# A change to a kernel

A Trainium2 kernel in raw Bass. Each change is traced through the code before it is run; then its result is given, and at the end why.

## The inputs

From the reference program:

~~~python
kernel_name = 'mk_xattn_ffn_d1_seqx_r8_073fe8'
~~~

The reference program's inputs, by name, type and shape:

~~~text
x: float32 [8, 128, 256]
ctx_512: float32 [8, 128, 64]
L0_xattn_Wq: float32 [256, 256]
L0_xattn_Wkv_expand: float32 [512, 64]
L0_xattn_Wout: float32 [256, 256]
L0_ffn_gate_weight: float32 [8, 256]
L0_ffn_gate_lora_A: float32 [16, 256]
L0_ffn_gate_lora_B: float32 [8, 16]
L0_ffn_gate_up_proj: float32 [8, 256, 256]
L0_ffn_down_proj: float32 [8, 128, 256]
L0_ffn_gup_lora_A: float32 [8, 16, 256]
L0_ffn_gup_lora_B: float32 [8, 256, 16]
L0_ffn_down_lora_A: float32 [8, 16, 128]
L0_ffn_down_lora_B: float32 [8, 256, 16]
~~~

## The kernel

This version passes the check below. Parts that the changes do not touch are left out, as marked.

~~~python
import concourse.bass as bass
# ... lines 2 to 7 stand in the diff
ALU = mybir.AluOpType
ACT = mybir.ActivationFunctionType
AX = mybir.AxisListType
def cross_attention_moe_kernel(nc, x, ctx_kv, Wq, Wkv, Wout, gate_w, gate_A, gate_B,
                               gate_up, down, gup_A, gup_B, down_A, down_B, out):
    P = 128
    B, S, H = x.shape
    L = ctx_kv.shape[2]
    HD = 16
    NH = H // HD
    E = gate_w.shape[0]
    R = gate_A.shape[0]
    I = down.shape[1]
    HC = H // P
    NT = B
    GT = 4
    NP = NT // 2
    PN = 2 * P
    NC = NH // 4
# ... lines 27 to 30 left out
    MASKED = -2.0 ** 127
# ... lines 32 to 38 stand in the diff
    SPARE = (7, 1)
# ... lines 40 to 45 stand in the diff
            return ctx.enter_context(nc.sbuf_tensor(name, shape, dt))
        def sem(name):
            return ctx.enter_context(nc.semaphore(name))
# ... lines 49 to 57 stand in the diff
        wkv_d = sb("wkv_d", [P, 2 * H])
        woT = sb("woT", [P, HC, H])
# ... lines 60 to 62 left out
        upB = sb("upB", [P, HC, E, 32])
        dnB = sb("dnB", [P, HC, E, 32])
# ... lines 65 to 70 stand in the diff
        ident = sb("ident", [P, P])
# ... lines 72 to 75 left out
        zero_col = sb("zero_col", [P, 1])
# ... lines 77 to 85 left out
        oT_sb = sb("oT_sb", [P, 4, P])
# ... lines 87 to 104 stand in the diff
        chosen = sb("chosen", [P, NT, E], BF16)
        ahead = [sb(f"ahead{g}", [P, len(GROUP[g]) + 1, E], BF16) for g in range(2)]
        tri = sb("tri", [P, P], BF16)
        ones = sb("ones", [P, P], BF16)
        slot = sb("slot", [P, NT, E])
        both = sb("both", [P, 2, NT])
        slot_sum = sb("slot_sum", [P, NT])
        index = sb("index", [P, 2, NT], U32)
        lsub = sb("lsub", [P, NT, E])
        lexp = sb("lexp", [P, NT, E])
        picked = sb("picked", [P, 2, NT, E])
# ... lines 116 to 118 left out
        wts = sb("wts", [P, 2, NT])
# ... lines 120 to 137 left out
        with ExitStack() as early:
            def sbe(name, shape, dt=F32):
                return early.enter_context(nc.sbuf_tensor(name, shape, dt))
            xhat = sbe("xhat", [P, 4, H])
# ... lines 142 to 149 stand in the diff
            q_f = sbe("q_f", [P, NC, NT * P])
# ... lines 151 to 156 stand in the diff
        X_BANK = lambda p: bank[(1, 4, 4, 7)[p]]
# ... lines 158 to 160 left out
        V_BANK = lambda g, k: bank[(4, 6)[k] if g else 6 + k]
# ... lines 162 to 172 stand in the diff
                c, j = divmod(n, 4)
                return w_up[:, c, j:E:4, :]
            return w_dn[:, n % 4:E:4, :]
# ... lines 176 to 182 stand in the diff
            if name not in made:
                made[name] = sem(name)
            return made[name]
# ... lines 186 to 189 left out
        out_v = out.rearrange("b s h -> s b h")
# ... lines 191 to 193 left out
        def _(sp):
# ... lines 195 to 211 left out
            sp.dma_start(gb_raw[:, :], gate_B).then_inc(ld["gate"], 16)
            sp.dma_start(gw_raw[:, :], gate_w).then_inc(ld["gate"], 16)
# ... lines 214 to 250 stand in the diff
            step = [0]
            def link(ins):
                step[0] += 1
                ins.then_inc(S_("pool_chain"), 1)
                pool.wait_ge(S_("pool_chain"), step[0])
# ... lines 256 to 304 left out
            for k in range(2):
                pool.iota(xrow1[:, :, k, H:H + 1].bitcast(I32), pattern=[[P, len(GROUP[1])], [0, 1]], base=TILES[1] * P + k * ROWS[1],
# ... lines 307 to 318 stand in the diff
                                            bounds_check=E * ROWS[g] - 1).then_inc(S_(f"x_scattered{g}"), 16)
            def gather_back(b):
                if b == 0:
                    pool.wait_ge(S_("y_stored"), 16 * TILES[0])
                    pool.wait_ge(S_("pv_done"), NT)
                for k in range(2):
                    pool.indirect_dma_start(yg[:, k, b, :], None, xs[0], bass.IndirectOffsetOnAxis(ap=index[:, k, b:b + 1], axis=0),
                                            bounds_check=E * ROWS[0] - 1).then_inc(y_back[b], 16)
            def scatter_tile(n):
# ... lines 328 to 334 stand in the diff
                j = T_ORDER[c]
# ... lines 336 to 338 left out
            for b in range(NT):
# ... lines 340 to 342 left out
                mask_chunk(b, 1)
# ... lines 344 to 365 stand in the diff
                act.activation(out_, in_, ACT.Copy, scale=scale).then_inc(S_(done), 1)
            act.dma_start(wkv_raw[:, :, :], wkv_v).then_inc(ld["wkv"], 16)
            act.dma_start(ctx_sb[:, 0:GT, :], ctx_v[:, 0:GT, :]).then_inc(ld["ctx0"], 16)
# ... lines 369 to 395 left out
            def values(g):
                act.wait_ge(S_("v_ones"), 1)
                for k in range(2):
# ... lines 399 to 407 stand in the diff
                w = (H, XW)[g]
                act.dma_start(rows, blank[:, None, 0:w].to_broadcast([P, hi - lo, w])).then_inc(S_(f"filled{g}"), 16)
# ... lines 410 to 426 left out
            def o_T_copy(b):
                act.wait_ge(S_("o_T"), b + 1)
                if b:
                    act.wait_ge(S_("o_out"), b)
                copy(o_T[:, :, :].rearrange("p a n -> p (a n)"), OT_BANK(b), "o_T_copied")
            def x2T_copy(t):
                act.wait_ge(S_("x2_T"), t + 1)
                copy(x2T[:, t, :, :], X2_BANK(t), "x2T_copied")
# ... lines 435 to 440 left out
            def x2_again(t):
                normalised(t, xrow1[:, t - GROUP[1][0], 1, 0:H], "x2hat_again")
            def x_copy(n):
# ... lines 444 to 450 stand in the diff
                    act.wait_ge(S_("gated_ready"), n - 1)
# ... lines 452 to 458 stand in the diff
            wq_copy()
# ... lines 460 to 473 left out
            for b in range(NT):
# ... lines 475 to 490 left out
                if b == 2:
                    input_copy(3)
# ... lines 493 to 499 stand in the diff
# ... lines 500 to 503 left out
                if b == GT:
# ... lines 505 to 550 stand in the diff
            def link(ins):
                step[0] += 1
                ins.then_inc(S_("dve_chain"), 1)
                dve.wait_ge(S_("dve_chain"), step[0])
# ... lines 555 to 604 left out
            def softmax_divide(b):
                dve.wait_ge(S_("on_ready"), b + 1)
                if b:
                    dve.wait_ge(S_("o_T"), b)
                dve.reciprocal(r_den[:, :, :], on[:, :, :, HD]).then_inc(S_("r_den_ready"), 1)
                dve.wait_ge(S_("r_den_ready"), b + 1)
                dve.tensor_tensor(o_heads, on[:, :, :, 0:HD], r_den[:, :, :, None].to_broadcast([P, 2, NH // 2, HD]), ALU.mult)\
                    .then_inc(S_("o_nat_ready"), 1)
            def residual(b):
                dve.wait_ge(S_("o_out"), b + 1)
                dve.tensor_tensor(x_sb[:, b, :], bank[7][:, 0:H], x_sb[:, b, :], ALU.add).then_inc(S_("x1_ready"), 1)
            def second_stats(b):
                dve.wait_ge(S_("x1_ready"), b + 1)
                norm_stats(1, b, "mv2_ready")
            def choose(r):
                ts = ROUTED[r]
                lo, hi, n = ts[0], ts[-1] + 1, len(ts)
# ... lines 622 to 624 left out
# ... lines 625 to 636 stand in the diff
                    j = t - GROUP[g][0]
                    ins = dve.tensor_tensor(ahead[g][:, j + 1, :], ahead[g][:, j, :], chosen[:, t, :], ALU.add)
                    if t == ts[-1]:
                        ins.then_inc(S_("chosen_ready"), 1)
                    else:
                        link(ins)
            def slots(r):
                ts = ROUTED[r]
# ... lines 645 to 651 stand in the diff
                dve.wait_ge(S_("slot_max"), r + 1)
                link(dve.tensor_tensor(both[:, 1, lo:hi], slot_sum[:, lo:hi], both[:, 0, lo:hi], ALU.subtract))
# ... lines 654 to 660 stand in the diff
# ... lines 661 to 672 left out
                dve.tensor_scalar(row_x[g][:, :], row_y[g][:, :], float(E * ROWS[g] + (SPARE[g] - 1) * P), None, ALU.min).then_inc(S_("tiles_mapped"), 1)
            def less_max(lo, hi):
# ... lines 675 to 684 stand in the diff
                for k in range(2):
                    link(dve.tensor_tensor(picked[:, k, lo:hi, :], picked[:, k, lo:hi, :], lexp[:, lo:hi, :], ALU.mult))
                link(dve.reduce_sum(e_two[:, :, lo:hi], picked[:, :, lo:hi, :], AX.X))
                link(dve.tensor_tensor(e_sum[:, lo:hi], e_two[:, 0, lo:hi], e_two[:, 1, lo:hi], ALU.add))
                link(dve.reciprocal(e_inv[:, lo:hi], e_sum[:, lo:hi]))
# ... lines 690 to 697 stand in the diff
                                         op0=ALU.mult, op1=ALU.add).then_inc(S_("out_ready"), 1)
            def gate(n):
                dve.wait_ge(S_("silu_ready"), n + 1)
                if n >= 2:
                    dve.wait_ge(S_("hT_ready"), n - 1)
                dve.tensor_tensor(h_f[:, n % 2, :], bank[2 + n % 2][:, I:2 * I], silu[:, n % 2, :], ALU.mult)\
# ... lines 704 to 712 stand in the diff
                    dve.wait_ge(S_("down_ready"), n - 1)
                dve.tensor_copy(hT[:, n % 2, :], bank[4][:, 0:P]).then_inc(S_("hT_copied"), 1)
            dve.memset(zero_col[:, :], 0.0).then_inc(S_("masks_made"), 1)
# ... lines 716 to 742 left out
            for b in range(NT):
# ... lines 744 to 751 left out
# ... lines 752 to 763 stand in the diff
# ... lines 764 to 774 left out
# ... lines 775 to 815 stand in the diff
        def _(pe):
            def products(out_, pairs, done=None, start=True, stop=True, **kw):
                for i, (a, m) in enumerate(pairs):
                    last = pe.matmul(out_, a, m, start=start and i == 0, stop=stop and i == len(pairs) - 1, **kw)
                if done:
                    last.then_inc(S_(done), 1)
# ... lines 822 to 969 left out
            def on_T(b):
# ... lines 971 to 973 left out
                else:
                    pe.wait_ge(S_("o_nat_ready"), b)
# ... lines 976 to 982 stand in the diff
            def o_T_(b):
                pe.wait_ge(S_("o_nat_ready"), b + 1)
# ... lines 985 to 992 stand in the diff
                    last = pe.transpose(OT_BANK(b)[:, ic * P:(ic + 1) * P],
                                        o_nat[:, :, :].rearrange("p h d -> p (h d)")[:, ic * P:(ic + 1) * P], ident[:, :])
                last.then_inc(S_("o_T"), 1)
            def out_proj(b):
                pe.wait_ge(S_("o_T_copied"), b + 1)
                if b:
                    pe.wait_ge(S_("x1_ready"), b)
                else:
                    pe.wait_ge(S_("xT_ready"), NP)
                products(bank[7][:, 0:H], [(o_T[:, ic, :], woT[:, ic, :]) for ic in range(HC)], "o_out")
            def x2_T(t):
                pe.wait_ge(S_("x2hat_ready"), t + 1)
                if t:
                    pe.wait_ge(S_("x2T_copied"), t)
                if t == GT - 1:
# ... lines 1008 to 1017 stand in the diff
                last.then_inc(S_("x2_T"), 1)
            def values(b):
                pe.wait_ge(S_("probs_ready"), NC * (b + 1))
                pe.wait_ge(S_("v_ready"), 2 * (b // GT + 1))
# ... lines 1022 to 1035 left out
                                         probsT[:, b % 2, 4 * j + c, :], start=True, stop=True)
# ... lines 1037 to 1044 stand in the diff
                    pe.wait_ge(S_("wr_ready"), 1)
                pe.wait_ge(S_("x2T_copied"), ROUTED[r][-1] + 1)
                for t in ROUTED[r]:
                    products(lg_at(t), [(x2T[:, t, ic, :], wr[:, ic, :]) for ic in range(HC)],
                             "lg_ready" if t == ROUTED[r][-1] else None)
            def positions(r):
# ... lines 1051 to 1074 stand in the diff
            columns = {}
            def gate_up(n):
                g = 0 if n < TILE0[1] else 1
                if n == TILE0[g]:
                    pe.wait_ge(S_("tiles_mapped"), g + 1)
                if n == 0:
# ... lines 1081 to 1092 stand in the diff
                    pe.wait_ge(S_("oT_copied"), NT)
                else:
                    pe.wait_ge(S_("hT_copied"), n)
                pe.transpose(bank[4][:, 0:P], h_f[:, n % 2, :], ident[:, :]).then_inc(S_("hT_ready"), 1)
            def down_step(n):
                pe.wait_ge(S_("hT_copied"), n + 1)
                if n == 0:
                    pe.wait_ge(S_("o_T_copied"), NT)
# ... lines 1101 to 1108 stand in the diff
            context_T(0)
# ... lines 1110 to 1133 left out
            for b in range(NT):
# ... lines 1135 to 1158 left out
                if b == 2:
                    x_T(3)
# ... lines 1161 to 1170 stand in the diff
# ... lines 1171 to 1182 left out
                if b == 3:
# ... lines 1184 to 1240 stand in the diff
        "L0_ffn_gup_lora_A", "L0_ffn_gup_lora_B", "L0_ffn_down_lora_A", "L0_ffn_down_lora_B"]
# ... lines 1242 to 1257 left out
~~~

## The check

Each version is built for the chip and then run in the instruction-level simulator with its race detector on. The run must end, and the outputs must be finite and agree with the reference within bounds. A version can fail by a data race, a semaphore race, a deadlock, NaN or inf, wrong values, a read of memory that it has not written, or a refusal by the build. The simulator fills memory that was never written with NaN and refuses most reads of bytes that still belong to an earlier tile. The race detector takes semaphore waits and drains, with what follows from them, as order. Queue order serves between TensorE's matmuls and transposes, except in the row-tile case below; on another engine it does not order a compute instruction's write after an earlier compute instruction's read, whatever the distance. It also counts as data races, when nothing orders them, two engines on one PSUM bank and 32-partition quadrant, reads included; two matmuls from different row tiles of one tiling mode into one bank and quadrant; and two Pool instructions in which different Q7 cores both read or both write the same 16 partitions, the cores being counted from each operand's start partition. A wait on an engine's compute instruction covers its earlier compute instructions. Most reads of SBUF or PSUM bytes last written under another tensor's name are refused, padding included.

## Change 1, to the kernel above

~~~diff
--- before.py
+++ after.py
@@ -2,6 +2,7 @@
 from concourse import mybir
 from contextlib import ExitStack
 F32 = mybir.dt.float32
+F32R = mybir.dt.float32r
 BF16 = mybir.dt.bfloat16
 I32 = mybir.dt.int32
 U32 = mybir.dt.uint32
@@ -32,7 +33,7 @@
     NM = (HC + 1) * E // 2
     T_ORDER = (2, 3, 0, 1)
     MERGE_BANK = lambda n: (4, 6, 7)[n % 3] if n < 6 else (4, 6)[n % 2]
-    ROUTED = ((0, 1, 2), (3, 4), (5, 6), (7,))
+    ROUTED = ((0, 1), (2, 3), (4, 5), (6,), (7,))
     GROUP = (range(0, 3), range(3, NT))
     ROWS = [len(g) * P for g in GROUP]
     TILES = [(2 * n + E * (P - 1)) // P for n in ROWS]
@@ -40,6 +41,9 @@
     TILE0 = (0, TILES[0])
     NTILE = sum(TILES)
     XW = 272
+    HIGHS = (0, 4, 1, 5, 2, 3, 6, 8, 9, 7, 10, 11)
+    HIGHS_AT = ((), (0,), (4, 1), (5,), (2,), (3,), (6,), (8,))
+    LOWS_AT = (0, 1, 2, 1, 1, 1, 1, 0)
     ctx = ExitStack()
     with ctx:
         def sb(name, shape, dt=F32):
@@ -49,9 +53,6 @@
         x_sb = sb("x_sb", [P, NT, H])
         ctx_sb = sb("ctx_sb", [P, NT, L])
         cT = sb("cT", [P, NT * P])
-        wo_raw = sb("wo_raw", [P, HC, H])
-        gw_raw = sb("gw_raw", [E, H])
-        ga_raw = sb("ga_raw", [R, H])
         gb_raw = sb("gb_raw", [E, R])
         gbT = sb("gbT", [R, E])
         wq_d = sb("wq_d", [P, HC, H])
@@ -65,6 +66,10 @@
         loraBT = sb("loraBT", [P, 2, 2, H])
         up_w = sb("up_w", [P, HC, E, 2 * I])
         dn_w = sb("dn_w", [P, E, H])
+        up_hi = sb("up_hi", [P, HC, E, 2 * I], F32R)
+        dn_hi = sb("dn_hi", [P, E, H], F32R)
+        up_lo = sb("up_lo", [P, HC, E, 2 * I], F32R)
+        dn_lo = sb("dn_lo", [P, E, H], F32R)
         probsT = sb("probsT", [P, 2, NH, P])
         yg = probsT[:, :, :, :].rearrange("p k h n -> p (k h n)").rearrange("p (k t c) -> p k t c", k=2, c=H)
         v_sb = sb("v_sb", [P, NT, NH, VW])
@@ -87,18 +92,14 @@
         r_den = sb("r_den", [P, 2, NH // 2])
         o_nat = sb("o_nat", [P, NH, HD])
         o_T = sb("o_T", [P, HC, P])
-        xrow0 = sb("xrow0", [P, len(GROUP[0]), H])
         xrow1 = sb("xrow1", [P, len(GROUP[1]), 2, XW])
         blank = sb("blank", [P, XW])
         dump = sb("dump", [P, TILES[1]], I32)
         y_row = sb("y_row", [P, TILES[1]], U32)
-        y_sb = sb("y_sb", [P, NTILE, H])
-        silu = sb("silu", [P, 2, P])
-        h_f = sb("h_f", [P, 2, P])
-        hT = sb("hT", [P, 2, P])
+        warm = sb("warm", [P, 1])
         lg = sb("lg", [P, NT, E])
         lmax = sb("lmax", [P, NT])
-        outranks = sb("outranks", [P, NT, E, 2 * E])
+        outranks = sb("outranks", [P, 2, E, 2 * E])
         earlier = sb("earlier", [P, E, E])
         upto = sb("upto", [1, E, E])
         rank = sb("rank", [P, NT, E])
@@ -142,8 +143,20 @@
             xT = sbe("xT", [P, 2, HC, PN])
             wq_raw = sbe("wq_raw", [P, HC, H])
             wkv_raw = sbe("wkv_raw", [P, 2 * HC, L])
-        x2T = sb("x2T", [P, NT, HC, P])
+            wo_raw = sbe("wo_raw", [P, HC, H])
+            gw_raw = sbe("gw_raw", [E, H])
+            ga_raw = sbe("ga_raw", [R, H])
+        with ExitStack() as early:
+            x2T = early.enter_context(nc.sbuf_tensor("x2T", [P, NT, HC, P], F32))
+        xh_hi = sb("xh_hi", [P, 3, HC, P], F32R)
+        xh_lo = sb("xh_lo", [P, 3, HC, P], F32R)
+        hT_hi = sb("hT_hi", [P, 2, P], F32R)
+        hT_lo = sb("hT_lo", [P, 2, P], F32R)
         xh = sb("xh", [P, 3, HC, P])
+        h_f = sb("h_f", [P, 2, P])
+        hT = sb("hT", [P, 2, P])
+        silu = sb("silu", [P, 2, P])
+        xrow0 = sb("xrow0", [P, len(GROUP[0]), H])
         with ExitStack() as early:
             def sbe(name, shape, dt=F32):
                 return early.enter_context(nc.sbuf_tensor(name, shape, dt))
@@ -151,6 +164,7 @@
             k_f = sbe("k_f", [P, NC, NT * P])
         xt = sb("xt", [P, NTILE, XW])
         rest_of_qk = sb("rest_of_qk", [P, 8 * P * 8 - NTILE * XW])
+        y_at = lambda n: xt[:, n, 0:H]
         xs = [nc.dram_tensor(f"xs{g}", (E * ROWS[g] + SPARE[g] * P, (H, XW)[g]), F32, kind="Internal").ap() for g in range(2)]
         ys1 = nc.dram_tensor("ys1", (TILES[1] * P + 2 * ROWS[1], H), F32, kind="Internal").ap()
         bank = [ctx.enter_context(nc.psum_tensor(f"bank{i}", [P, 512], F32)) for i in range(8)]
@@ -162,11 +176,12 @@
         S_BANK = lambda b, j: bank[j if b < 2 else j % 2]
         M_BANK = lambda b: bank[6][0:NH, PN:PN + P]
         OT_BANK = lambda b: bank[6 if b < NT - 2 else 5][:, 0:HC * P]
-        X2_BANK = lambda t: bank[0 if t == GT - 1 else 5][:, 0:HC * P].rearrange("p (a n) -> p a n", a=HC)
+        X2_BANK = lambda t: bank[0 if t in (3, 4, 5) else 5][:, 0:HC * P].rearrange("p (a n) -> p a n", a=HC)
         XT_BANK = lambda n: bank[7 if n >= TILE0[1] and n % 2 else 0][:, 0:HC * P].rearrange("p (a n) -> p a n", a=HC)
         lg_at = lambda t: bank[1][:, t * E:(t + 1) * E]
-        slot_at = lambda t: bank[1][:, (NT + t) * E:(NT + t + 1) * E]
-        count_at = lambda g: bank[1][0:1, (2 * NT + g) * E:(2 * NT + g + 1) * E]
+        call_of = lambda t: [t in r for r in ROUTED].index(True)
+        slot_at = lambda lo, hi: bank[1 if call_of(lo) < 2 else 7][:, (NT + lo) * E:(NT + hi) * E]
+        count_at = lambda g: bank[7 if g else 1][0:1, 2 * NT * E:(2 * NT + 1) * E]
         group_of = lambda t: 0 if t in GROUP[0] else 1
         def merge_slice(w_up, w_dn, n):
             if n < HC * E // 2:
@@ -176,7 +191,9 @@
         ld = {n: sem("ld_" + n) for n in ("x0", "x1", "x2", "x3", "ctx0", "ctx1", "wq", "wkv", "wo", "gate", "upA", "upB",
                                           "dnA", "dnB", "up0", "up1", "dn")}
         m_loaded = [sem(f"m_loaded{i}") for i in range(2)]
-        tile_loaded = [sem(f"tile_loaded{n}") for n in range(NTILE)]
+        load_of = lambda n: (n + 1) // 2 if n < TILES[0] else (TILES[0] + 1) // 2 + (n - TILES[0] + 1) // 2
+        loaded_with = [sum(load_of(m) == load_of(n) for m in range(NTILE)) for n in range(NTILE)]
+        tile_loaded = [sem(f"tile_loaded{k}") for k in range(load_of(NTILE - 1) + 1)]
         y_back = [sem(f"y_back{b}") for b in range(NT)]
         made = {}
         def S_(name):
@@ -214,37 +231,37 @@
             sp.dma_start(ga_raw[:, :], gate_A).then_inc(ld["gate"], 16)
             for b in range(1, NT):
                 load_max(b)
-            def load_tiles(g):
-                sp.wait_ge(S_("tiles_mapped"), g + 1)
-                sp.wait_ge(S_(f"x_scattered{g}"), 16 * 2 * len(GROUP[g]))
-                if g == 0:
-                    sp.wait_ge(S_("sT_ready"), NC * NT)
-                for i in range(TILES[g]):
+            def load_tiles(g, lo, hi):
+                if lo == 0:
+                    sp.wait_ge(S_("tiles_mapped"), g + 1)
+                    sp.wait_ge(S_(f"x_scattered{g}"), 16 * 2 * len(GROUP[g]))
+                    if g == 0:
+                        sp.wait_ge(S_("sT_ready"), NC * NT)
+                for i in range(lo, hi):
                     row = sp.value_load(row_x[g][0:1, i:i + 1], min_val=0, max_val=E * ROWS[g] + (SPARE[g] - 1) * P)
                     n = TILE0[g] + i
-                    sp.dma_start(xt[:, n, 0:(H, XW)[g]], xs[g][bass.ds(row, P), :]).then_inc(tile_loaded[n], 16)
+                    sp.dma_start(xt[:, n, 0:(H, XW)[g]], xs[g][bass.ds(row, P), :]).then_inc(tile_loaded[load_of(n)], 16)
             def store_tiles(lo, hi):
                 for n in range(lo, hi):
                     sp.wait_ge(S_("y_copied"), n + 1)
                     row = sp.value_load(row_x[0][0:1, n:n + 1], min_val=0, max_val=E * ROWS[0] + (SPARE[0] - 1) * P)
-                    sp.dma_start(xs[0][bass.ds(row, P), :], y_sb[:, n, :]).then_inc(S_("y_stored"), 16)
-            def store_out(b):
-                sp.wait_ge(S_("out_ready"), b + 1)
-                sp.dma_start(out_v[:, b, :], x_sb[:, b, :]).then_inc(S_("stored"), 16)
-            load_tiles(0)
-            store_tiles(0, 5)
-            load_tiles(1)
-            store_tiles(5, TILES[0])
-            for b in GROUP[0]:
-                store_out(b)
+                    sp.dma_start(xs[0][bass.ds(row, P), :], y_at(n)).then_inc(S_("y_stored"), 16)
+            load_tiles(0, 0, TILES[0])
+            store_tiles(0, 6)
+            load_tiles(1, 0, 6)
+            for i in range(6, TILES[0]):
+                load_tiles(1, i, i + 1)
+                store_tiles(i, i + 1)
+            load_tiles(1, TILES[0], TILES[1])
             sp.wait_ge(S_("y_scattered"), 16 * TILES[1])
             sp.wait_ge(S_("pv_done"), NT)
             for b in GROUP[1]:
                 j = b - GROUP[1][0]
                 sp.dma_start(yg[:, :, b, :], ys1[TILES[1] * P:, :].rearrange("(k j p) c -> j p k c", k=2, p=P)[j])\
                     .then_inc(y_back[b], 16)
-            for b in GROUP[1]:
-                store_out(b)
+            for n, b in enumerate(GROUP[1]):
+                sp.wait_ge(S_("out_ready"), n + 1)
+                sp.dma_start(out_v[:, b, :], x_sb[:, b, :]).then_inc(S_("stored"), 16)
             sp.wait_ge(S_("stored"), 16 * NT)
         @block.gpsimd
         def _(pool):
@@ -307,12 +324,20 @@
                           channel_multiplier=1).then_inc(S_("dest_made"), 1)
             pool.wait_ge(S_("dest_made"), 2)
             pool.wait_ge(S_("router_consts"), 11)
-            def scatter_rows(t):
+            lows = [0]
+            def merge_lows(count):
+                for i in range(lows[0], lows[0] + count):
+                    n = HIGHS[i]
+                    pool.wait_ge(S_("highs_ready"), i + 1)
+                    pool.tensor_tensor(merge_slice(up_lo, dn_lo, n), merge_slice(up_w, dn_w, n),
+                                       merge_slice(up_hi, dn_hi, n).bitcast(F32), ALU.subtract).then_inc(S_("lows_ready"), 1)
+                lows[0] += count
+            def scatter_rows(t, ks=(0, 1)):
                 g = group_of(t)
-                pool.wait_ge(S_("slots_ready"), 1 + [t in r for r in ROUTED].index(True))
+                pool.wait_ge(S_("slots_ready"), 1 + call_of(t))
                 if t == GROUP[g][0]:
                     pool.wait_ge(S_(f"filled{g}"), 16 * (1 + g))
-                for k in range(2):
+                for k in ks:
                     pool.wait_ge(S_("x2hat_ready" if g == 0 or k == 0 else "x2hat_again"), t + 1 if g == 0 or k == 0 else t - 2)
                     row = xrow0[:, t, :] if g == 0 else xrow1[:, t - GROUP[1][0], k, :]
                     pool.indirect_dma_start(xs[g], bass.IndirectOffsetOnAxis(ap=index[:, k, t:t + 1], axis=0), row, None,
@@ -328,7 +353,7 @@
                 pool.wait_ge(S_("y_copied"), n + 1)
                 i = n - TILE0[1]
                 pool.wait_ge(S_("y_row_ready"), i + 1)
-                pool.indirect_dma_start(ys1, bass.IndirectOffsetOnAxis(ap=y_row[:, i:i + 1], axis=0), y_sb[:, n, :],
+                pool.indirect_dma_start(ys1, bass.IndirectOffsetOnAxis(ap=y_row[:, i:i + 1], axis=0), y_at(n),
                                         None, bounds_check=TILES[1] * P + 2 * ROWS[1] - 1).then_inc(S_("y_scattered"), 16)
             def mask_chunk(b, c):
                 pool.wait_ge(S_("exp_done"), NC * b + c + 1)
@@ -344,22 +369,35 @@
                 if b >= 3 and b != GT + 2:
                     normaliser(1, b - 3, b - 2, "mv2_ready", b - 2)
                 if b == NT - 1:
-                    scatter_rows(0)
+                    scatter_rows(2)
                 mask_chunk(b, 2)
                 mask_chunk(b, 3)
+                if b == GT + 2:
+                    scatter_rows(0)
+                    scatter_rows(1)
                 if b == 0:
                     normaliser(0, 6, 8, "mv1_ready", 8)
-            scatter_rows(1)
+                merge_lows(LOWS_AT[b])
             normaliser(1, 5, 6, "mv2_ready", 6)
-            scatter_rows(2)
+            scatter_rows(3, (0,))
             normaliser(1, 6, 7, "mv2_ready", 7)
+            scatter_rows(3, (1,))
             normaliser(1, 7, 8, "mv2_ready", 8)
-            for t in GROUP[1]:
+            for t in range(4, NT):
                 scatter_rows(t)
+            merge_lows(5)
             for i in range(TILES[1]):
                 scatter_tile(TILE0[1] + i)
-                if 1 <= i < 4:
-                    gather_back(i - 1)
+                if 12 <= i < 15:
+                    gather_back(i - 12)
+            for b in GROUP[0]:
+                for k in range(2):
+                    pool.wait_ge(S_("y_weighed"), 2 * b + k + 1)
+                    ins = pool.tensor_tensor(x_sb[:, b, :], yg[:, k, b, :], x_sb[:, b, :], ALU.add)
+                    if k == 0:
+                        link(ins)
+                    else:
+                        ins.then_inc(S_("early_ready"), 1)
         @block.scalar
         def _(act):
             def copy(out_, in_, done, scale=1.0):
@@ -399,9 +437,9 @@
                     act.wait_ge(S_(f"v_proj_{k}"), g + 1)
                     copy(v_sb[:, g * GT + k:(g + 1) * GT:2, :, 0:HD],
                          V_BANK(g, k)[:, :].rearrange("p (t h d) -> p t h d", t=2, d=HD), "v_ready")
-            def exp_logits(lo, hi, n):
-                act.wait_ge(S_("lsub_ready"), n)
-                act.activation(lexp[:, lo:hi, :], lsub[:, lo:hi, :], ACT.Exp).then_inc(S_("lexp_ready"), 1)
+            def merge_high(n):
+                act.wait_ge(S_("merged"), n + 1)
+                copy(merge_slice(up_hi, dn_hi, n), merge_slice(up_w, dn_w, n), "highs_ready")
             def fill(g, lo, hi):
                 act.wait_ge(S_("blank_made"), 1)
                 rows = xs[g][lo * P:hi * P, :].rearrange("(r p) c -> p r c", p=P)
@@ -444,7 +482,15 @@
                 act.wait_ge(S_("xt_T"), n + 1)
                 if n >= 3:
                     act.wait_ge(S_("gu_ready"), n - 2)
-                copy(xh[:, n % 3, :, :], XT_BANK(n), "xt_copied")
+                if n < TILE0[1]:
+                    copy(xh[:, n % 3, :, :], XT_BANK(n), "xt_copied")
+                else:
+                    copy(xh_hi[:, n % 3, :, :], XT_BANK(n), "xt_copied")
+            def hT_high(n):
+                act.wait_ge(S_("hT_ready"), n + 1)
+                if n >= TILE0[1] + 2:
+                    act.wait_ge(S_("down_ready"), n - 1)
+                copy(hT_hi[:, n % 2, :], bank[4][:, 0:P], "hT_high")
             def silu_step(n):
                 act.wait_ge(S_("gu_ready"), n + 1)
                 if n >= 2:
@@ -452,7 +498,7 @@
                 act.activation(silu[:, n % 2, :], bank[2 + n % 2][:, 0:I], ACT.Silu).then_inc(S_("silu_ready"), 1)
             def y_copy(n):
                 act.wait_ge(S_("down_ready"), n + 1)
-                copy(y_sb[:, n, :], bank[6][:, 0:H], "y_copied")
+                copy(y_at(n), bank[6][:, 0:H], "y_copied")
             wkv_copy(0)
             context_copy(0)
             input_copy(0)
@@ -493,7 +539,7 @@
                     context_copy(3)
                 if b >= 2:
                     o_T_copy(b - 2)
-                if b >= GT:
+                if GT <= b < NT - 1:
                     x2T_copy(b - GT)
                 exp_chunk(b, 2)
                 exp_chunk(b, 3)
@@ -505,46 +551,70 @@
                     values(1)
                 if 3 <= b < NT - 1:
                     x2_normalise(b - 3)
+                if b == GT + 2:
+                    x2T_copy(3)
+                for n in HIGHS_AT[b]:
+                    merge_high(n)
                 if b == 0:
                     fill(0, 0, E * len(GROUP[0]) + SPARE[0])
                 if b in (2, 4):
                     half = E * len(GROUP[1]) // 2
                     fill(1, *((0, half) if b == 2 else (half, 2 * half + 1)))
+            act.activation(warm[:, :], zero_col[:, :], ACT.Silu).then_inc(S_("warm_made"), 1)
+            o_T_copy(NT - 2)
             x2_normalise(4)
-            o_T_copy(NT - 2)
+            x2_again(3)
             x2T_copy(4)
             x2_normalise(5)
             oT_copy(NT - 1)
-            exp_logits(0, 3, 1)
-            x2_again(3)
+            x2T_copy(5)
             x_copy(0)
-            x2T_copy(5)
             o_T_copy(NT - 1)
             x2_normalise(6)
             x_copy(1)
             silu_step(0)
             x2_again(4)
-            for s in range(NTILE):
-                if s == 0:
-                    x2T_copy(6)
+            x2T_copy(6)
+            for s in range(TILE0[1]):
+                if s == 1:
                     x2_normalise(7)
                 if s == 2:
                     x2T_copy(7)
-                if s + 2 < NTILE and s + 2 != TILE0[1] and s + 2 != TILE0[1] + 1:
+                if s + 2 < TILE0[1]:
                     x_copy(s + 2)
-                if s + 1 < NTILE and s + 1 != TILE0[1]:
+                if s + 1 < TILE0[1]:
                     silu_step(s + 1)
-                if s in (1, 2, 3):
+                if s:
+                    y_copy(s - 1)
+                if s == 0:
+                    x2_again(5)
+                if s in (2, 3):
                     x2_again(4 + s)
-                if s >= 1 and s != TILE0[1]:
+                if 5 <= s < 9:
+                    merge_high(HIGHS[s + 3])
+            y_copy(TILE0[1] - 1)
+            x_copy(TILE0[1])
+            x_copy(TILE0[1] + 1)
+            silu_step(TILE0[1])
+            for s in range(TILE0[1], NTILE):
+                hT_high(s)
+                if s + 2 < NTILE:
+                    x_copy(s + 2)
+                if s + 1 < NTILE:
+                    silu_step(s + 1)
+                if s > TILE0[1]:
                     y_copy(s - 1)
-                if s == TILE0[1] - 1:
-                    y_copy(s)
-                    x_copy(s + 1)
-                    x_copy(s + 2)
-                    silu_step(s + 1)
             y_copy(NTILE - 1)
-            exp_logits(3, NT, 2)
+            act.wait_ge(S_("lsub_ready"), 1)
+            act.activation(lexp[:, :, :], lsub[:, :, :], ACT.Exp).then_inc(S_("lexp_ready"), 1)
+            act.wait_ge(S_("weights_ready"), 1)
+            for b in GROUP[0]:
+                act.wait_ge(y_back[b], 32)
+                for k in range(2):
+                    act.activation(yg[:, k, b, :], yg[:, k, b, :], ACT.Copy, scale=wts[:, k, b:b + 1]).then_inc(S_("y_weighed"), 1)
+            for n, b in enumerate(GROUP[0]):
+                act.wait_ge(S_("early_ready"), n + 1)
+                act.dma_start(out_v[:, b, :], x_sb[:, b, :]).then_inc(S_("stored"), 16)
         @block.vector
         def _(dve):
             step = [0]
@@ -625,12 +695,12 @@
                 link(dve.tensor_copy(lg[:, lo:hi, :], bank[1][:, lo * E:hi * E].rearrange("p (t e) -> p t e", e=E)))
                 other = lg[:, lo:hi, None, :].to_broadcast([P, n, E, E])
                 own = lg[:, lo:hi, :, None].to_broadcast([P, n, E, E])
-                dve.tensor_tensor(outranks[:, lo:hi, :, 0:E], other, own, ALU.is_gt).then_inc(S_("above_made"), 1)
-                link(dve.tensor_tensor(outranks[:, lo:hi, :, E:2 * E], other, own, ALU.is_equal))
-                link(dve.tensor_tensor(outranks[:, lo:hi, :, E:2 * E], outranks[:, lo:hi, :, E:2 * E],
+                dve.tensor_tensor(outranks[:, 0:n, :, 0:E], other, own, ALU.is_gt).then_inc(S_("above_made"), 1)
+                link(dve.tensor_tensor(outranks[:, 0:n, :, E:2 * E], other, own, ALU.is_equal))
+                link(dve.tensor_tensor(outranks[:, 0:n, :, E:2 * E], outranks[:, 0:n, :, E:2 * E],
                                        earlier[:, None, :, :].to_broadcast([P, n, E, E]), ALU.mult))
                 dve.wait_ge(S_("above_made"), r + 1)
-                link(dve.reduce_sum(rank[:, lo:hi, :], outranks[:, lo:hi, :, :], AX.X))
+                link(dve.reduce_sum(rank[:, lo:hi, :], outranks[:, 0:n, :, :], AX.X))
                 link(dve.tensor_scalar(chosen[:, lo:hi, :], rank[:, lo:hi, :], 1.5, None, ALU.is_lt))
                 for t in ts:
                     g = group_of(t)
@@ -645,7 +715,7 @@
                 lo, hi, n = ts[0], ts[-1] + 1, len(ts)
                 dve.wait_ge(S_("pos_ready"), r + 1)
                 dve.wait_ge(S_("chosen_ready"), r + 1)
-                link(dve.tensor_tensor(slot[:, lo:hi, :], bank[1][:, (NT + lo) * E:(NT + hi) * E].rearrange("p (t e) -> p t e", e=E),
+                link(dve.tensor_tensor(slot[:, lo:hi, :], slot_at(lo, hi).rearrange("p (t e) -> p t e", e=E),
                                        chosen[:, lo:hi, :], ALU.mult))
                 dve.reduce_max(both[:, 0, lo:hi], slot[:, lo:hi, :], AX.X).then_inc(S_("slot_max"), 1)
                 link(dve.reduce_sum(slot_sum[:, lo:hi], slot[:, lo:hi, :], AX.X))
@@ -654,7 +724,7 @@
                 dve.tensor_scalar(index[:, :, lo:hi], both[:, :, lo:hi], -1.0, None, ALU.add).then_inc(S_("slots_ready"), 1)
             def map_tiles(g):
                 n, m = TILES[g], len(GROUP[g])
-                dve.wait_ge(S_("pos_ready"), len(ROUTED) if g else 1)
+                dve.wait_ge(S_("pos_ready"), len(ROUTED) if g else 2)
                 link(dve.tensor_tensor(over[g][:, :, :], count_at(g)[:, :, None].to_broadcast([1, E, m]), full[g][:, :, :], ALU.is_gt))
                 link(dve.reduce_sum(n_tiles[:, :], over[g][:, :, :], AX.X))
                 dve.tensor_scalar(skip[:, :], n_tiles[:, :], -float(P), float(ROWS[g]), ALU.mult, ALU.add)\
@@ -675,10 +745,10 @@
                 link(dve.reduce_max(lmax[:, lo:hi], lg[:, lo:hi, :], AX.X))
                 dve.tensor_tensor(lsub[:, lo:hi, :], lg[:, lo:hi, :], lmax[:, lo:hi, None].to_broadcast([P, hi - lo, E]), ALU.subtract)\
                     .then_inc(S_("lsub_ready"), 1)
-            def pair_weights(lo, hi, nth, r):
+            def pair_weights(lo, hi):
                 n = hi - lo
-                dve.wait_ge(S_("lexp_ready"), nth)
-                dve.wait_ge(S_("slots_ready"), r)
+                dve.wait_ge(S_("lexp_ready"), 1)
+                dve.wait_ge(S_("slots_ready"), len(ROUTED))
                 for k in range(2):
                     link(dve.tensor_tensor(picked[:, k, lo:hi, :], slot[:, lo:hi, :],
                                            both[:, k, lo:hi, None].to_broadcast([P, n, E]), ALU.is_equal))
@@ -690,8 +760,8 @@
                 dve.tensor_tensor(wts[:, :, lo:hi], e_two[:, :, lo:hi], e_inv[:, None, lo:hi].to_broadcast([P, 2, n]), ALU.mult)\
                     .then_inc(S_("weights_ready"), 1)
             def add_pair(b):
-                dve.wait_ge(S_("weights_ready"), 1 + group_of(b))
-                dve.wait_ge(y_back[b], 32 if group_of(b) == 0 else 16)
+                dve.wait_ge(S_("weights_ready"), 1)
+                dve.wait_ge(y_back[b], 16)
                 link(dve.scalar_tensor_tensor(out=x_sb[:, b, :], in0=yg[:, 0, b, :], scalar=wts[:, 0, b:b + 1], in1=x_sb[:, b, :],
                                               op0=ALU.mult, op1=ALU.add))
                 dve.scalar_tensor_tensor(out=x_sb[:, b, :], in0=yg[:, 1, b, :], scalar=wts[:, 1, b:b + 1], in1=x_sb[:, b, :],
@@ -704,9 +774,21 @@
                     .then_inc(S_("gated_ready"), 1)
             def row_of_y(n):
                 i = n - TILE0[1]
-                dve.wait_ge(tile_loaded[n], 16)
+                dve.wait_ge(tile_loaded[load_of(n)], 16 * loaded_with[n])
                 dve.tensor_tensor(y_row[:, i:i + 1], xt[:, n, H:H + 1].bitcast(I32), dump[:, i:i + 1], ALU.max)\
                     .then_inc(S_("y_row_ready"), 1)
+            def x_low(n):
+                dve.wait_ge(S_("xt_copied"), n + 1)
+                if n >= TILE0[1] + 3:
+                    dve.wait_ge(S_("gu_ready"), n - 2)
+                dve.tensor_tensor(xh_lo[:, n % 3, :, :], XT_BANK(n), xh_hi[:, n % 3, :, :].bitcast(F32), ALU.subtract)\
+                    .then_inc(S_("x_low"), 1)
+            def hT_low(n):
+                dve.wait_ge(S_("hT_high"), n - TILE0[1] + 1)
+                if n >= TILE0[1] + 2:
+                    dve.wait_ge(S_("down_ready"), n - 1)
+                dve.tensor_tensor(hT_lo[:, n % 2, :], bank[4][:, 0:P], hT_hi[:, n % 2, :].bitcast(F32), ALU.subtract)\
+                    .then_inc(S_("hT_copied"), 1)
             def hT_copy(n):
                 dve.wait_ge(S_("hT_ready"), n + 1)
                 if n >= 2:
@@ -752,12 +834,17 @@
                 if b >= 3 and b < NT - 1:
                     residual(b - 3)
                     second_stats(b - 3)
+                if b == GT + 2:
+                    choose(0)
                 if b == NT - 1:
-                    choose(0)
-                    slots(0)
-                    map_tiles(0)
+                    choose(1)
                     residual(GT)
                     second_stats(GT)
+                    slots(1)
+                    softmax_divide(b - 1)
+                    map_tiles(0)
+                    residual(NT - 3)
+                    second_stats(NT - 3)
                 if b + 2 < NT:
                     max_chunk(b + 2, 2)
                     max_chunk(b + 2, 3)
@@ -775,41 +862,44 @@
                 if b > GT:
                     merge(2 * b - 4)
                     merge(2 * b - 3)
-                if b >= 1:
+                if b == GT + 2:
+                    slots(0)
+                if 1 <= b < NT - 1:
                     softmax_divide(b - 1)
-            residual(NT - 3)
-            second_stats(NT - 3)
-            less_max(0, 3)
-            softmax_divide(NT - 1)
             residual(NT - 2)
             second_stats(NT - 2)
-            choose(1)
+            softmax_divide(NT - 1)
+            choose(2)
             residual(NT - 1)
             second_stats(NT - 1)
-            slots(1)
             gate(0)
-            for s in range(NTILE):
+            slots(2)
+            for s in range(TILE0[1]):
                 hT_copy(s)
-                if s >= TILE0[1]:
-                    row_of_y(s)
+                if s + 1 < TILE0[1]:
+                    gate(s + 1)
+                if s == 0:
+                    choose(3)
+                if s == 1:
+                    slots(3)
+                if s == 2:
+                    choose(4)
+                if s == 4:
+                    slots(4)
+                    map_tiles(1)
+                if s == 7:
+                    less_max(0, NT)
+            x_low(TILE0[1])
+            x_low(TILE0[1] + 1)
+            gate(TILE0[1])
+            for s in range(TILE0[1], NTILE):
+                hT_low(s)
+                if s + 2 < NTILE:
+                    x_low(s + 2)
                 if s + 1 < NTILE:
                     gate(s + 1)
-                if s == 0:
-                    choose(2)
-                if s == 1:
-                    slots(2)
-                if s == 3:
-                    choose(3)
-                if s == 4:
-                    slots(3)
-                    map_tiles(1)
-                if s == 6:
-                    pair_weights(0, 3, 1, 1)
-                if s == 8:
-                    less_max(3, NT)
-                if TILE0[1] + 5 <= s < TILE0[1] + 8:
-                    add_pair(s - TILE0[1] - 5)
-            pair_weights(3, NT, 2, len(ROUTED))
+                row_of_y(s)
+            pair_weights(0, NT)
             for b in GROUP[1]:
                 add_pair(b)
         @block.tensor
@@ -976,7 +1066,9 @@
                 if b == 1:
                     pe.wait_ge(S_("cT_lo"), NP)
                 if b >= 3:
-                    pe.wait_ge(S_("x2T_copied"), GT + 1 if b == NT - 1 else min(b - 2, GT - 1))
+                    pe.wait_ge(S_("x2T_copied"), min(b - 2, GT - 1))
+                if b == NT - 1:
+                    pe.wait_ge(S_("o_T_copied"), NT - 1)
                 for c in range(4):
                     last = pe.transpose(bank[5][:, c * P:(c + 1) * P], oT_sb[:, c, :], ident[:, :])
                 last.then_inc(S_("on_ready"), 1)
@@ -985,8 +1077,6 @@
                 pe.wait_ge(S_("mT_copied"), min(b + 4, NT))
                 if b == NT - 3:
                     pe.wait_ge(S_("merged"), 2 * b)
-                if b == NT - 1:
-                    pe.wait_ge(S_("x2T_copied"), 6)
                 if b:
                     pe.wait_ge(S_("o_T_copied"), b)
                 for ic in range(HC):
@@ -1008,10 +1098,8 @@
                     pe.wait_ge(S_("max_done"), NC * NT)
                 elif t < GT - 1:
                     pe.wait_ge(S_("o_nat_ready"), t + 3)
-                else:
-                    pe.wait_ge(S_("o_T_copied"), NT if t > 5 else NT - 1)
-                    if t == 5:
-                        pe.wait_ge(S_("o_nat_ready"), NT)
+                elif t == 6:
+                    pe.wait_ge(S_("o_T_copied"), NT)
                 row = xrow0[:, t, :] if t in GROUP[0] else xrow1[:, t - GROUP[1][0], 0, :]
                 for ic in range(HC):
                     last = pe.transpose(X2_BANK(t)[:, ic, :], row[:, ic * P:(ic + 1) * P], ident[:, :])
@@ -1037,8 +1125,10 @@
                 last.then_inc(S_("pv_done"), 1)
             def logits(r):
                 if r:
-                    pe.wait_ge(S_("slots_ready"), r)
+                    pe.wait_ge(S_("chosen_ready"), r)
                     if r == 1:
+                        pe.wait_ge(S_("slots_ready"), 1)
+                    if r == 2:
                         pe.wait_ge(S_("tiles_mapped"), 1)
                 else:
                     pe.wait_ge(S_("max_done"), NC * NT)
@@ -1051,24 +1141,26 @@
                 pe.wait_ge(S_("chosen_ready"), r + 1)
                 if r == 0:
                     pe.wait_ge(S_("router_consts"), 11)
+                if r == 2:
+                    pe.wait_ge(S_("x1_ready"), NT)
                 for t in ROUTED[r]:
                     g = group_of(t)
                     j = t - GROUP[g][0]
                     closes = t == GROUP[g][-1]
-                    products(slot_at(t), [(tri[:, :], chosen[:, t, :]), (ones[:, :], ahead[g][:, j, :])],
-                             "pos_ready" if t == ROUTED[r][-1] and not closes else None)
+                    products(slot_at(t, t + 1), [(tri[:, :], chosen[:, t, :]), (ones[:, :], ahead[g][:, j, :])],
+                             "pos_ready" if t == ROUTED[r][-1] and t != NT - 1 else None)
                     if closes:
-                        products(count_at(g), [(ones[:, 0:1], ahead[g][:, j + 1, :])], "pos_ready")
+                        products(count_at(g), [(ones[:, 0:1], ahead[g][:, j + 1, :])], "pos_ready" if t == NT - 1 else None)
             def tile_T(n):
-                pe.wait_ge(tile_loaded[n], 16)
+                pe.wait_ge(tile_loaded[load_of(n)], 16 * loaded_with[n])
                 if n == 0:
-                    pe.wait_ge(S_("x2T_copied"), GT)
+                    pe.wait_ge(S_("x2T_copied"), 6)
+                elif n <= TILE0[1]:
+                    pe.wait_ge(S_("xt_copied"), n)
                 elif n == TILE0[1] + 1:
-                    pe.wait_ge(S_("x1_ready"), NT)
-                elif n < TILE0[1] + 1:
-                    pe.wait_ge(S_("xt_copied"), n)
+                    pe.wait_ge(S_("tiles_mapped"), 2)
                 else:
-                    pe.wait_ge(S_("xt_copied"), n - 1)
+                    pe.wait_ge(S_("x_low"), n - 1 - TILE0[1])
                 for ic in range(HC):
                     last = pe.transpose(XT_BANK(n)[:, ic, :], xt[:, n, ic * P:(ic + 1) * P], ident[:, :])
                 last.then_inc(S_("xt_T"), 1)
@@ -1081,12 +1173,19 @@
                     pe.wait_ge(S_("merged"), NM)
                     pe.wait_ge(S_("exp_done"), NC * NT)
                 columns[n] = pe.value_load(w_at[g][0:1, n - TILE0[g]:n - TILE0[g] + 1], min_val=0, max_val=(E - 1) * H)
-                pe.wait_ge(S_("xt_copied"), n + 1)
                 if n >= 2:
                     pe.wait_ge(S_("gated_ready"), n - 1)
-                products(bank[2 + n % 2][:, 0:2 * I],
-                         [(xh[:, n % 3, ic, :], up_w[:, ic, :, :].rearrange("p e o -> p (e o)")[:, bass.ds(columns[n], 2 * I)])
-                          for ic in range(HC)], "gu_ready")
+                picked = lambda w, ic: w[:, ic, :, :].rearrange("p e o -> p (e o)")[:, bass.ds(columns[n], 2 * I)]
+                if g == 0:
+                    pe.wait_ge(S_("xt_copied"), n + 1)
+                    products(bank[2 + n % 2][:, 0:2 * I], [(xh[:, n % 3, ic, :], picked(up_w, ic)) for ic in range(HC)], "gu_ready")
+                else:
+                    if n == TILE0[1]:
+                        pe.wait_ge(S_("lows_ready"), NM)
+                    pe.wait_ge(S_("x_low"), n - TILE0[1] + 1)
+                    products(bank[2 + n % 2][:, 0:2 * I],
+                             [(a[:, n % 3, ic, :], picked(w, ic)) for ic in range(HC)
+                              for a, w in ((xh_hi, up_hi), (xh_hi, up_lo), (xh_lo, up_hi))], "gu_ready")
             def hidden_T(n):
                 pe.wait_ge(S_("gated_ready"), n + 1)
                 if n == 0:
@@ -1101,8 +1200,12 @@
                     pe.wait_ge(S_("mT_copied"), NT)
                 else:
                     pe.wait_ge(S_("y_copied"), n)
-                products(bank[6][:, 0:H], [(hT[:, n % 2, :], dn_w[:, :, :].rearrange("p e h -> p (e h)")[:, bass.ds(columns[n], H)])],
-                         "down_ready")
+                picked = lambda w: w[:, :, :].rearrange("p e h -> p (e h)")[:, bass.ds(columns[n], H)]
+                if n < TILE0[1]:
+                    products(bank[6][:, 0:H], [(hT[:, n % 2, :], picked(dn_w))], "down_ready")
+                else:
+                    products(bank[6][:, 0:H], [(a[:, n % 2, :], picked(w)) for a, w in
+                                               ((hT_hi, dn_hi), (hT_hi, dn_lo), (hT_lo, dn_hi))], "down_ready")
             pe.wait_ge(S_("ident_made"), 1)
             pe.wait_ge(ld["wkv"], 16)
             wkv_T(0)
@@ -1161,10 +1264,14 @@
                     context_T(3)
                 if GT <= b < NT - 1:
                     x2_T(b - GT)
+                if b == GT + 2:
+                    logits(0)
                 if b == NT - 1:
-                    positions(0)
+                    positions(1)
                 if b >= 2:
                     o_T_(b - 2)
+                if b == NT - 1:
+                    on_T(b - 1)
                 scores(b + 2 if b + 2 < NT else None, (2, 3), b, (0, 1))
                 if b == 0:
                     pe.wait_ge(ld["upA"], 64)
@@ -1184,57 +1291,66 @@
                     k_proj(3)
                 if b == GT:
                     v_proj(1)
+                if b == NT - 1:
+                    out_proj(NT - 3)
+                    o_T_(NT - 2)
                 if b > GT:
                     pe.wait_ge(S_("oT_copied"), b)
                     pe.wait_ge(S_("mT_copied"), min(b + 2, NT))
                     pe.wait_ge(S_("o_T_copied"), b - 1)
                     lora_products(range(2 * b - 4, 2 * b - 2))
                 if b == GT + 2:
-                    logits(0)
-                if b >= 2:
+                    positions(0)
+                if 2 <= b < NT - 1:
                     out_proj(b - 2)
-                if b >= 1:
+                if 1 <= b < NT - 1:
                     on_T(b - 1)
                 if b == GT + 2:
                     x2_T(GT - 1)
-            o_T_(NT - 2)
+                    logits(1)
             x2_T(4)
+            out_proj(NT - 2)
             values(NT - 1)
-            out_proj(NT - 2)
-            logits(1)
+            x2_T(5)
             on_T(NT - 1)
             tile_T(0)
-            x2_T(5)
+            logits(2)
             o_T_(NT - 1)
-            positions(1)
-            tile_T(1)
             gate_up(0)
             out_proj(NT - 1)
+            tile_T(1)
             x2_T(6)
-            for s in range(NTILE):
-                last_of_group = s == TILE0[1] - 1
+            positions(2)
+            for s in range(TILE0[1]):
                 if s == 2:
                     x2_T(7)
-                if s + 2 < NTILE and s + 2 not in (TILE0[1], TILE0[1] + 1):
+                if s == 4:
+                    positions(4)
+                if s + 2 < TILE0[1]:
                     tile_T(s + 2)
-                if s == 1:
-                    logits(2)
-                if s + 1 < NTILE and not last_of_group:
+                if s == 0:
+                    logits(3)
+                if s + 1 < TILE0[1]:
                     gate_up(s + 1)
                 if s == 2:
-                    positions(2)
-                if s == 3:
-                    logits(3)
-                if s == 5:
+                    logits(4)
+                hidden_T(s)
+                if s:
+                    down_step(s - 1)
+                if s == 1:
                     positions(3)
+            down_step(TILE0[1] - 1)
+            tile_T(TILE0[1])
+            tile_T(TILE0[1] + 1)
+            gate_up(TILE0[1])
+            for s in range(TILE0[1], NTILE):
+                if s + 1 < NTILE:
+                    gate_up(s + 1)
                 hidden_T(s)
-                if s and s != TILE0[1]:
+                if s + 2 < NTILE:
+                    tile_T(s + 2)
+                if s > TILE0[1]:
                     down_step(s - 1)
-                if last_of_group:
-                    down_step(s)
-                    tile_T(s + 1)
-                    tile_T(s + 2)
-                    gate_up(s + 1)
             down_step(NTILE - 1)
 _INS = ["x", "ctx_512", "L0_xattn_Wq", "L0_xattn_Wkv_expand", "L0_xattn_Wout", "L0_ffn_gate_weight",
         "L0_ffn_gate_lora_A", "L0_ffn_gate_lora_B", "L0_ffn_gate_up_proj", "L0_ffn_down_proj",
~~~

### Trace

1. Hunks in order.
 - Constants: ROUTED becomes five calls; HIGHS, HIGHS_AT and LOWS_AT are new.
 - SBUF: up_hi, dn_hi, up_lo and dn_lo (F32R) are added; y_sb goes; outranks shrinks; wo_raw, gw_raw, ga_raw and x2T become short-lived; xh_hi, xh_lo, hT_hi, hT_lo, xh, h_f, hT, silu and xrow0 take that region; y_at aliases xt.
 - PSUM: X2_BANK uses bank 0 for t=3,4,5; slot_at and count_at use bank 7 from call 2 on.
 - Semaphores: tile_loaded is shared by pairs.
 - SP: loads and stores are interleaved. Pool: merge_lows, earlier scatters, final adds. ACT: merge_high, hT_high, y_weighed, output DMAs. DVE: x_low, hT_low, reordered routing. PE: three-product F32R matmuls for group 1, reordered tail.

2. Sizes. dn_w `[P, E, H]` and H//P give HC=2 and E=8 (NM=12 then matches the 12 HIGHS). TILES=(13,17), TILE0[1]=13, NTILE=30. The new weights take 16+8+16+8=48 KiB. Removed are y_sb 30, outranks 3, and wo/gw/ga 4 KiB, so growth is about 11 KiB. The total cannot be formed because allocations are left out.

3. Does a short-lived buffer collide with its successor? The first early block is xhat 0–4 KiB, xT 4–8, wq_raw 8–10, wkv_raw 10–11, wo_raw 11–13, gw_raw 13–14, ga_raw 14–15. x2T covers 0–8, and after its exit xh_hi 0–3, xh_lo 3–6, hT_hi 6–7, hT_lo 7–8. xh is 8–11, h_f/hT/silu 11–14, xrow0 14–17, and q_f starts at 17, clear of the early block. x2T is last read by `logits(4)` at PE s=2; xh_hi is first written by x_copy(13) after `xt_T` 14, a later PE instruction whose wait covers the read. xrow0[0] needs out_proj(0) through x1 and the statistics; the gw/ga reads on PE are left out. Every printed order closes.

4. xt as y storage: y_copy(n) waits down_ready n+1, which follows tile_T(n) through the x and hidden chain. row_of_y(n) reads column H, outside `xt[:, n, 0:H]`. No overlap.

5. tile_loaded pairs: n=0 alone, (1,2)…(11,12); 13 alone, (14,15)…(28,29). Waits use 16*loaded_with, the full sum, so partial counts meet no wait. Could pair (18,19) deadlock? SP loads 13–18, then load 19 precedes store_tiles(6,7). It does not.

6. Routing banks. logits(1) waits chosen_ready 1 and slots_ready 1; positions(1) waits chosen_ready 2, and choose(1) follows slots(0) on DVE. logits(2) waits tiles_mapped 1, after slots(1). Bank 7: positions(2) waits x1_ready 8, so out_proj(7) has been read; positions(3) waits chosen_ready 4, whose choose(3) follows slots(2); positions(4) follows slots(3) likewise. tile_T(13) in bank 7 has no tiles_mapped wait, but its load waits `tiles_mapped` 2 on SP. pos_ready gets one increment per call: call 1 ends on t=3, call 4 on the count for t=7. Two engines never meet unordered here.

7. Banks 0 and 5. x2_T(3), (4), (5) wait max_done 32 and then x2T_copied 3, 4, 5; tile_T(0) waits 6. on_T(7) waits o_T_copied 7 and o_nat_ready 7; x2_T(6) waits o_T_copied 8. Closed by those counts.

8. Could the tail deadlock? At b=6, PE logits(0) needs x2T_copied 2 (ACT b=5), DVE choose(0) then frees positions(0), DVE slots(0) frees Pool scatter_rows(0). At b=7, positions(1) frees slots(1), scatter_rows(2), then masks 2 and 3, and values(7) after the loop. PE on_T(6) now precedes scores at b=7 and needs oT_copy(6); its place among ACT's exp chunks is left out. After the loop ACT's x_copy(0) needs tile_T(0), which precedes o_T_(7) on PE, and o_T_copy(7) follows x_copy(0): consistent. out_proj(7), tile_T(1), x2_T(6) and positions(2) meet ACT x2_normalise(6), x_copy(1), silu(0) without a cycle.

9. merge_high: the late loop takes HIGHS[8..11]=9,7,10,11 at s=5..8. LOWS_AT sums to 7 and merge_lows(5) completes 12; at each b the high count is at least the low count (1,3,4,5,6,7). gate_up(13) waits lows_ready 12. `HIGHS_AT[2]` needs merged 5; those early merges are left out.

10. Group 1 first trips. ACT x_copy(13), (14), silu(13); DVE x_low(13), (14), gate(13); PE gate_up(14), hidden_T(13), tile_T(15). tile_T(15) waits x_low 2-1=1, so x_low(13) has read bank 7. hT_high(13) then hT_low(13) read bank 4 in sequence; hidden_T(14) waits hT_copied 14, produced by hT_low(13). Slot reuse: n=16 waits gu_ready 14; hT_hi for n=15 waits down_ready 14, issued at PE s=14. At the last trip, s=29, down_step(28) then down_step(29) and y_copy(29) follow. The cycle stays open-ended nowhere.

11. Operands. x_low and hT_low have one PSUM input each, as the Trainium skill's PSUM page requires for VectorE; Pool's merges touch SBUF only. Both operands of each three-product matmul are F32R, written as F32R by ACT, DVE or Pool. The dropped low×low term is tiny. Logits stay F32, so the routing is unchanged. The Trainium skill does not say how the build judges F32R outputs.

12. Ending. ACT waits weights_ready and y_back 32 (two gathers), scales yg; Pool waits y_weighed 2b+k+1 and links the first add before the second. ACT DMAs wait early_ready n+1. `stored` sums to 128 from two queues and is waited on only at that sum. x_sb's DVE writer is covered through weights_ready.

13. Weighing: no printed line shows a failure. The riskiest new access is xh_hi over x2T, closed by `act.wait_ge(S_("xt_T"), n + 1)`. Residual doubt sits with unseen ACT ordering at b=7, the SBUF total and F32R checks. The forecast is a pass.

Verdict before the run: it passes the check (chance of passing: 75 in 100).

### Result

The version passed the check. It also gave the right result on a Trainium2 chip.

## Why change 1 passed

A near version failed with a data race:

~~~text
PsumBankConflict: PSUM bank conflict (core 0): PE WRITE(bank1) and the earlier DVE READ(bank1) both use PSUM bank 1, partitions 0-31, and nothing orders them: the earlier instruction is DVE instruction #124 and engine PE is only synchronized with DVE instructions through #121.
Prior Instruction I-1976 : DVE TensorTensor wait:S[chosen_ready]>=1 out=[dt.float32@slot_set:[[64, 128], [1, 16]]] in=[dt.float32@bank1_set+64:[[512, 128], [1, 16]], dt.bfloat16@chosen_set:[[64, 128], [1, 16]]] op=AluOpType.mult  update:S[dve_chain]++1
[cut]
~~~

From that version to this one:

~~~diff
--- before.py
+++ after.py
@@ -1127,4 +1127,6 @@
                 if r:
                     pe.wait_ge(S_("chosen_ready"), r)
+                    if r == 1:
+                        pe.wait_ge(S_("slots_ready"), 1)
                     if r == 2:
                         pe.wait_ge(S_("tiles_mapped"), 1)
~~~

The weakest place is bank 1 at `logits(1)`. The change replaced the old wait `pe.wait_ge(S_("slots_ready"), r)` with one on `chosen_ready`, which only shows that DVE's `choose` has finished. For calls 0 and 1, `slots` afterwards reads bank 1 too, through `slot_at(lo, hi)`, while `logits(1)` writes bank 1 at other columns.

The line `pe.wait_ge(S_("slots_ready"), 1)` under `if r == 1` keeps PE behind the last instruction of `slots(0)`, so its bank 1 read is covered.

The near version lacks exactly those two lines. Its message names the pair: a PE write of bank 1, and DVE's `mult` reading `bank1_set+64`. That is the `slot` product of call 0, since (NT + 0) * E = 8 * 8 = 64. PE was ordered only through #121; the read is #124.

The rule is in the message and agrees with the Trainium skill's PSUM page: two engines may not use one bank and 32-partition quadrant unordered, whatever the columns.

For r = 2, `tiles_mapped` 1 follows `slots(1)` on DVE. From call 2 on, `slots` reads bank 7, so `chosen_ready` suffices for bank 1. This version also gave the right result on a chip; no chip run of the near one is shown.

The trace in hindsight. Step 6 decided it: it cites the waits on `chosen_ready` 1 and `slots_ready` 1 before `logits(1)`, but never says that the second guards DVE's bank 1 read in `slots(0)`.

Step 7 is false in "x2_T(3), (4), (5) wait max_done 32": only t = 3 (`t == GT - 1`) takes that wait; 4 and 5 come later on the same queue.

Steps 3, 8 and 9 rested partly on left-out lines, step 2 could not form the space total, and step 11 left the build's view of F32R open. The pass settles for the checker the ACT ordering at b = 7, the space and F32R; the chip run gave the right result.

To carry over. When a wait on a late semaphore is swapped for an earlier one to start a PSUM writer sooner, list every read by another engine in that bank between the two increments, even at other columns, and find the wait that still covers each.
